# A change to a kernel

A Trainium2 kernel in raw Bass. Each change is traced through the code before it is run; then its result is given, and at the end why.

## The inputs

From the reference program:

~~~python
kernel_name = 'mk_dlrm_tower_d1_rec_r8_637d7f'
~~~

The reference program's inputs, by name, type and shape:

~~~text
dense_ctx: float32 [512, 16]
ids: int32 [512, 27]
tbl_0: float32 [1250, 128]
tbl_1: float32 [1000, 128]
tbl_2: float32 [1000, 128]
tbl_3: float32 [1250, 128]
tbl_4: float32 [12500, 128]
tbl_5: float32 [12500, 128]
tbl_6: float32 [1250, 128]
tbl_7: float32 [125000, 128]
tbl_8: float32 [1000, 128]
tbl_9: float32 [12500, 128]
tbl_10: float32 [1250, 128]
tbl_11: float32 [1250, 128]
tbl_12: float32 [1000, 128]
tbl_13: float32 [1250, 128]
tbl_14: float32 [12500, 128]
tbl_15: float32 [1000, 128]
tbl_16: float32 [12500, 128]
tbl_17: float32 [1000, 128]
tbl_18: float32 [1000, 128]
tbl_19: float32 [1250, 128]
tbl_20: float32 [1250, 128]
tbl_21: float32 [12500, 128]
tbl_22: float32 [1000, 128]
tbl_23: float32 [1000, 128]
tbl_24: float32 [1250, 128]
tbl_25: float32 [1000, 128]
tbl_26: float32 [12500, 128]
W_top1: float32 [367, 512]
b_top1: float32 [512]
W_top2: float32 [512, 256]
b_top2: float32 [256]
W_top3: float32 [256, 1]
~~~

## The kernel

This version passes the check below.

~~~python
from contextlib import ExitStack
import concourse.bass as bass
from concourse import mybir
F32 = mybir.dt.float32
F32R = mybir.dt.float32r
I32 = mybir.dt.int32
ALU = mybir.AluOpType
ACT = mybir.ActivationFunctionType
B, F, D = 512, 27, 128
DENSE, H1, H2 = 16, 512, 256
P = 128
STRIP = 32
BANK = 512
M1, M2 = H1 // P, H2 // P
TILES = [(b, P) for b in range(0, B, P)]
TP = 125
TP_EVEN = TP // 16 * 16
FOUND = [(1, 0, 8), (2, 0, 8), (8, 0, 8), (12, 0, 8), (15, 0, 8), (17, 0, 8), (18, 0, 8), (22, 0, 8), (23, 0,
         8), (25, 0, 8), (0, 128, 10), (3, 128, 10)]
JOBS = [(s0, B - s0) for _, s0, _ in FOUND]
CHUNKS = [c for _, _, c in FOUND]
MOST = max(CHUNKS)
NEEDED = [len([1 for s0, _ in JOBS if s0 <= b0]) for b0, _ in TILES]
MARK_SIZE = 1024
def chunks(n):
    return 1 << (MARK_SIZE // n).bit_length() - 1
UNITS = [(j, c, c + chunks(n)) for j, (_, n) in enumerate(JOBS) for c in range(0, CHUNKS[j], chunks(n))]
def units_of(j):
    return [u for u in UNITS if u[0] == j]
HALF = [units_of(j)[(len(units_of(j)) + 1) // 2][1] for j in range(len(JOBS))]
def chunks_in(j, h):
    return (0, HALF[j]) if h == 0 else (HALF[j], CHUNKS[j])
def units_in(j, h):
    return [u for u in units_of(j) if (u[1] >= HALF[j]) == bool(h)]
BY_ACT = [u for u in UNITS if u[0] >= 1 and u[2] == CHUNKS[u[0]]]
BY_DVE = [u for u in UNITS if u not in BY_ACT]
MB = 8
MARK_BUFS, RAW_BUFS, SPLIT_BUFS, ROW_BUFS = MB, 3, 3, 2
IDS_BANKS, AWAY_BUFS = 3, 2
def through(units, j):
    return len([u for u in units if u[0] <= j])
def lows(j):
    return 2 * j + 1
PLACES = [f for f in range(F) if f not in [x for x, _, _ in FOUND]] + [f for f, _, _ in FOUND[::-1]]
def place_of(j):
    return F - 1 - j
N_GATHERED = [F - n for n in NEEDED]
SLOTS = max(N_GATHERED)
AT_ID = [sum(N_GATHERED[:i]) for i in range(len(TILES))]
PER_BANK = BANK // P
F_PITCH = -(-F // PER_BANK) * PER_BANK
GROUPS = [[range(g, min(g + PER_BANK, ng)) for g in range(0, ng, PER_BANK)] for ng in N_GATHERED]
RING_BANKS = 3
K_STEPS = (F - 1) // 2
PAIRS = F * K_STEPS
BLOCKS = -(-(PAIRS + DENSE) // P)
PAIRS_IN = [min(P, PAIRS - c * P) for c in range(BLOCKS)]
K_IN = [min(P, PAIRS + DENSE - c * P) for c in range(BLOCKS)]
DENSE_AT = PAIRS_IN[-1]
EARLY = P // K_STEPS + 1
MIDDLE = 2 * P // K_STEPS + 1
WARM_FIRST = 5
WARM_SECOND = 0
GRAM_PARTS = 4
ORDER = """
find 0 0, find 0 1, find 1 0, find 1 1, turn 0 0, find 2 0, find 2 1, find 3 0, find 3 1, find 4 0
turn 0 1, find 4 1, turn 0 2, find 5 0, turn 0 3, find 5 1, turn 0 4, find 6 0, find 6 1, find 7 0
find 7 1, turn 1 0, find 8 0, find 8 1, find 9 0, turn 1 1, find 9 1, find 10 0, turn 1 2, turn 1 3
find 10 1, gram 0 0, gram 0 1, find 11 0, gram 0 2, gram 0 3, find 11 1, turn 2 0, turn 2 1, gram 1 0
gram 1 1, gram 1 2, pairs 0 0, pairs 0 1, turn 2 2, pairs 0 2, gram 1 3, turn 2 3, l1 0 0, l1 0 1
l1 0 2, l1 0 3, l1 0 4, gram 2 0, gram 2 1, gram 2 2, pairs 1 0, turn 3 0, pairs 1 1, pairs 1 2
l2 0 0, l2 0 1, gram 2 3, l3 0, l1 1 0, turn 3 1, l1 1 1, l1 1 2, l1 1 3, l1 1 4, l2 1 0, pairs 2 0
l2 1 1, pairs 2 1, pairs 2 2, turn 3 2, l3 1, l1 2 0, turn 3 3, l1 2 1, gram 3 0, gram 3 1, l1 2 2
l1 2 3, l1 2 4, gram 3 2, gram 3 3, l2 2 0, l2 2 1, pairs 3 0, pairs 3 1, l3 2, pairs 3 2, l1 3 0
l1 3 1, l1 3 2, l1 3 3, l1 3 4, l2 3 0, l2 3 1, l3 3
"""
def steps():
    words = [w.split() for w in ORDER.replace("\n", ",").split(",") if w.strip()]
    return [(kind, *(int(n) for n in at)) for kind, *at in words]
STEPS = steps()
PACE = """
8 marks_used 1, 10 marks_used 3, 12 marks_used 6, 14 marks_used 8, 16 marks_used 10, 18 marks_used 13
20 marks_used 15, 22 marks_used 18, 24 marks_used 20, 26 turned 4, 28 marks_used 25, 30 marks_used 27
32 marks_used 30, 34 turned 6, 36 marks_used 35, 38 marks_used 38, 40 turned 9, 42 gram_part 2
44 gram_part 3, 46 marks_used 50, 48 gram_part 5, 50 products 2, 52 l1_done 1, 54 gram_part 7, 56 paired 6
58 products 3, 60 l1_done 7
"""
def paces():
    rows = [w.split() for w in PACE.replace("\n", ",").split(",") if w.strip()]
    return {int(gather): (of, int(value)) for gather, of, value in rows}
def takes(step):
    kind, i, *part = step
    if kind == "find":
        return [(kind, i)] if part[0] == 0 else []
    if kind in ("l1", "l2"):
        return [(kind, i, m) for m in range(M1 if kind == "l1" else M2)] if part[0] == 0 else []
    return [] if kind == "gram" else [step]
RING = [use for s in STEPS for use in takes(s)]
MOVED = [s for s in STEPS if s[0] == "turn" or s[0] == "find" and s[2] == 1]
TURNS = [s for s in STEPS if s[0] == "turn"]
def in_ring(moved):
    return RING.index(moved[:2] if moved[0] == "find" else moved)
LAST_OF = [max(e for e, s in enumerate(MOVED)
               if (s[1] <= i if s[0] == "turn" else JOBS[s[1]][0] <= TILES[i][0])) for i in range(len(TILES))]
FIRST_RING = max(in_ring(s) for s in MOVED[:LAST_OF[0] + 1]) + 1
LAST_OF[0] = max(e for e, s in enumerate(MOVED) if in_ring(s) < FIRST_RING)
LATE_RING = len([use for s in STEPS[:STEPS.index(("find", len(JOBS) - 1, 1))] for use in takes(s)])
def ring_at(use):
    e = RING.index(use)
    if e >= LATE_RING:
        at = (e - LATE_RING) % (IDS_BANKS + RING_BANKS)
        return RING_BANKS + 2 + at if at < IDS_BANKS else at - IDS_BANKS
    return e % (RING_BANKS + 2 if e < FIRST_RING else RING_BANKS)
def marks_order():
    made, used, before = 0, 0, []
    for s in STEPS:
        n = min(len(UNITS), used + MARK_BUFS)
        before.append(UNITS[made:n])
        made = max(made, n)
        if s[0] == "find":
            used += len(units_in(s[1], s[2]))
    return before
def build(nc, ids, found_ids, tables, w1, w2, small, denseT, out):
    ctx = ExitStack()
    with ctx:
        def sb(name, shape, dt=F32):
            return ctx.enter_context(nc.sbuf_tensor(name, shape, dt))
        def pb(name, shape):
            return ctx.enter_context(nc.psum_tensor(name, shape, F32))
        def sem(name):
            return ctx.enter_context(nc.semaphore(name))
        ids_sb = sb("ids_sb", [P, sum(N_GATHERED)], I32)
        rows = sb("rows", [P, ROW_BUFS, SLOTS, D])
        rowsT = sb("rowsT", [P, B, F_PITCH])
        rowsT_f = rowsT[:, :, :].rearrange("p b f -> p f b")
        raw = sb("raw", [TP, RAW_BUFS, MOST * D])
        high = sb("high", [TP, SPLIT_BUFS, MOST * D], F32R)
        low = sb("low", [TP, SPLIT_BUFS, MOST * D], F32R)
        fids = sb("fids", [len(FOUND), B], I32)
        fids_r = sb("fids_r", [P, B], F32R)
        pick = sb("pick", [P, len(FOUND), P], F32R)
        row_no_i = {c: sb(f"row_no_i{c}", [P, c], I32) for c in sorted(set(CHUNKS))}
        row_no = {c: sb(f"row_no{c}", [P, c]) for c in sorted(set(CHUNKS))}
        away = sb("away", [TP, AWAY_BUFS, MARK_SIZE])
        marks = sb("marks", [TP, MARK_BUFS, MARK_SIZE], F32R)
        gram = sb("gram", [P, F + K_STEPS, STRIP])
        pairs = sb("pairs", [P, F, K_STEPS])
        pairs_flat = pairs[:, :, :].rearrange("p a k -> p (a k)")
        zT = sb("zT", [P, BLOCKS, B])
        w1_sb = sb("w1_sb", [P, BLOCKS, H1])
        w2_sb = sb("w2_sb", [P, M1, H2])
        small_sb = sb("small_sb", [P, M1 + M2 + M2])
        b1_sb, b2_sb, w3_sb = small_sb[:, 0:M1], small_sb[:, M1:M1 + M2], small_sb[:, M1 + M2:]
        h1T = sb("h1T", [P, M1, P])
        h2T = sb("h2T", [P, M2, P])
        y_sb = sb("y_sb", [1, B])
        ident = sb("ident", [P, P])
        still = sb("still", [P, P])
        ring = pb("ring", [P, RING_BANKS, BANK])
        ids_ps = pb("ids_ps", [P, IDS_BANKS, BANK])
        gram_ps = pb("gram_ps", [P, STRIP, STRIP])
        ids_in = sem("ids_in")
        fids_in = sem("fids_in")
        first_half_in = [sem(f"first_half_in{h}") for h in range(2)]
        raw_in = [sem(f"raw_in{r}") for r in range(RAW_BUFS)]
        w1_in = sem("w1_in")
        w2_in = sem("w2_in")
        small_in = sem("small_in")
        dense_in = sem("dense_in")
        still_ready = sem("still_ready")
        ident_zero = sem("ident_zero")
        ident_ready = sem("ident_ready")
        row_no_made = sem("row_no_made")
        row_no_ready = sem("row_no_ready")
        gram_cleared = sem("gram_cleared")
        pick_ready = sem("pick_ready")
        fids_cleared = sem("fids_cleared")
        fids_ready = sem("fids_ready")
        row_in = [[sem(f"row_in{r}_{s}") for s in range(SLOTS)] for r in range(ROW_BUFS)]
        high_ready = sem("high_ready")
        low_ready = sem("low_ready")
        spread = sem("spread")
        first_marked = sem("first_marked")
        marked = sem("marked")
        marked_too = sem("marked_too")
        away_ready = sem("away_ready")
        marks_used = sem("marks_used")
        turned = sem("turned")
        taken = sem("taken")
        products = sem("products")
        gram_part = sem("gram_part")
        regrouped = sem("regrouped")
        repeated = sem("repeated")
        early_ready = sem("early_ready")
        middle_ready = sem("middle_ready")
        late_ready = sem("late_ready")
        paired = sem("paired")
        z_ready = sem("z_ready")
        z_ready_too = sem("z_ready_too")
        l1_done = sem("l1_done")
        h1_ready = sem("h1_ready")
        l2_done = sem("l2_done")
        h2_ready = sem("h2_ready")
        h2_ready_too = sem("h2_ready_too")
        l3_done = sem("l3_done")
        y_ready = sem("y_ready")
        out_done = sem("out_done")
        def ring_bank(use):
            at = ring_at(use)
            if at < RING_BANKS:
                return ring[:, at, :]
            if at >= RING_BANKS + 2:
                return ids_ps[:, at - RING_BANKS - 2, :]
            at = (at - RING_BANKS) * STRIP // 2
            return gram_ps[:, at:at + STRIP // 2, :].rearrange("p g j -> p (g j)")
        def mark_of(unit, c):
            n = JOBS[unit[0]][1]
            return marks[:, UNITS.index(unit) % MARK_BUFS, (c - unit[1]) * n:(c - unit[1] + 1) * n]
        def marks_of(unit):
            j, c0, c1 = unit
            return marks[:, UNITS.index(unit) % MARK_BUFS, 0:(c1 - c0) * JOBS[j][1]].rearrange(
                "p (c b) -> p c b", c=c1 - c0)
        def window(n, a0, a1):
            flat = gram[0:n, :, :].rearrange("p j i -> p (j i)")
            start = flat[:, (a0 + 1) * STRIP + a0:]
            return bass.AP(start.tensor, start.offset,
                           [list(start.ap[0]), [STRIP + 1, a1 - a0], [STRIP, K_STEPS]])
        block = ctx.enter_context(nc.Block())
        @block.sync
        def _(sp):
            sp.dma_start(ids_sb[:, :], ids).then_inc(ids_in, 16)
            for k, (f, _, c) in enumerate(FOUND):
                if k >= RAW_BUFS:
                    sp.wait_ge(low_ready, lows(k - RAW_BUFS))
                    if k == RAW_BUFS:
                        sp.wait_ge(marks_used, len(units_in(0, 0)))
                whole = tables[f].rearrange("(p r) d -> p (r d)", r=c)
                if k == 0:
                    for h in range(2):
                        d0, d1 = (x * D for x in chunks_in(k, h))
                        for p0, p1 in ((0, TP_EVEN), (TP_EVEN, TP)):
                            sp.dma_start(raw[p0:p1, k, d0:d1], whole[p0:p1, d0:d1]).then_inc(first_half_in[h], 16)
                else:
                    for p0, p1 in ((0, TP_EVEN), (TP_EVEN, TP)):
                        sp.dma_start(raw[p0:p1, k % RAW_BUFS, 0:c * D],
                                     whole[p0:p1, :]).then_inc(raw_in[k % RAW_BUFS], 16)
                if k == 1:
                    sp.dma_start(small_sb[:, :], small).then_inc(small_in, 16)
                if k == 4:
                    sp.dma_start(zT[DENSE_AT:DENSE_AT + DENSE, BLOCKS - 1, :], denseT).then_inc(dense_in, 16)
                if 4 <= k < 4 + BLOCKS:
                    c = k - 4
                    whole_16 = K_IN[c] // 16 * 16
                    for p0, p1 in ((0, whole_16), (whole_16, K_IN[c])):
                        if p1 > p0:
                            sp.dma_start(w1_sb[p0:p1, c, :], w1[c * P + p0:c * P + p1, :]).then_inc(w1_in, 16)
                if k == 4 + BLOCKS:
                    sp.dma_start(w2_sb[:, :, :], w2.rearrange("(m p) n -> p m n", p=P)).then_inc(w2_in, 16)
            sp.wait_ge(y_ready, len(TILES))
            sp.dma_start(out, y_sb[:, :]).then_inc(out_done, 16)
            sp.wait_ge(out_done, 16)
        @block.gpsimd
        def _(pool):
            nc.gpsimd.memset(still[:, :], 0.0).then_inc(still_ready, 1)
            nc.gpsimd.memset(ident[:, :], 0.0).then_inc(ident_zero, 1)
            pool.wait_ge(ident_zero, 1)
            nc.gpsimd.affine_select(out=ident[:, :], in_=ident[:, :], compare_op=ALU.not_equal, fill=1.0,
                                    base=0, pattern=[[-1, P]], channel_multiplier=1).then_inc(ident_ready, 1)
            for c in row_no_i:
                nc.gpsimd.iota(row_no_i[c][:, :], pattern=[[1, c]], base=0,
                               channel_multiplier=c).then_inc(row_no_made, 1)
            for i, (_, n) in enumerate(TILES):
                if i == 0:
                    pool.wait_ge(ids_in, 16)
                for s in range(N_GATHERED[i]):
                    if i >= ROW_BUFS and s % PER_BANK == 0:
                        pool.wait_ge(turned, TURNS.index(("turn", i - ROW_BUFS, s // PER_BANK)) + 1)
                    of, value = paces().get(AT_ID[i] + s, ("", 0))
                    if of == "marks_used":
                        pool.wait_ge(marks_used, value)
                    if of == "turned":
                        pool.wait_ge(turned, value)
                    if of == "l1_done":
                        pool.wait_ge(l1_done, value)
                    if of == "paired":
                        pool.wait_ge(paired, value)
                    if of == "gram_part":
                        pool.wait_ge(gram_part, value)
                    if of == "products":
                        pool.wait_ge(products, value)
                    nc.gpsimd.indirect_dma_start(
                        out=rows[0:n, i % ROW_BUFS, s, :], out_offset=None, in_=tables[PLACES[s]],
                        in_offset=bass.IndirectOffsetOnAxis(ap=ids_sb[0:n, AT_ID[i] + s:AT_ID[i] + s + 1], axis=0),
                    ).then_inc(row_in[i % ROW_BUFS][s], 16)
        @block.tensor
        def _(pe):
            def use_ring(use):
                at = RING.index(use)
                held = [x for x in RING[:at] if ring_at(x) == ring_at(use)]
                if held:
                    kind, i, *part = held[-1]
                    if kind == "pairs":
                        wait_z(i, part[0])
                    elif kind == "l1":
                        pe.wait_ge(h1_ready, M1 * i + part[0] + 1)
                    elif kind == "l2":
                        wait_h2(i, part[0])
                    elif kind == "l3":
                        pe.wait_ge(y_ready, i + 1)
                    else:
                        pe.wait_ge(taken, MOVED.index(("find", i, 1) if kind == "find" else held[-1]) + 1)
                return ring_bank(use)
            def wait_z(i, c):
                if c == 1:
                    pe.wait_ge(z_ready_too, i + 1)
                else:
                    pe.wait_ge(z_ready, 2 * i + c // 2 + 1)
            def wait_h2(i, m):
                pe.wait_ge(h2_ready_too if m else h2_ready, i + 1)
            def spread_ids(j):
                b0, n = JOBS[j]
                if j >= IDS_BANKS:
                    pe.wait_ge(marked, through(BY_DVE, j - IDS_BANKS))
                if j - IDS_BANKS >= 1:
                    pe.wait_ge(away_ready, j - IDS_BANKS)
                if j == IDS_BANKS:
                    pe.wait_ge(pick_ready, 2)
                nc.tensor.matmul(ids_ps[:, j % IDS_BANKS, 0:n], pick[:, j, :], fids_r[:, b0:b0 + n],
                                 start=True, stop=True).then_inc(spread, 1)
            def warm(times, bank):
                for _ in range(times):
                    nc.tensor.matmul(bank[:, 0:P], still[:, :], still[:, :], start=True, stop=True)
            pe.wait_ge(still_ready, 1)
            warm(WARM_FIRST, ring[:, 0, :])
            pe.wait_ge(fids_ready, 1)
            pe.wait_ge(pick_ready, 1)
            for j in range(IDS_BANKS):
                spread_ids(j)
            warm(WARM_SECOND, ring[:, 0, :])
            pe.wait_ge(ident_ready, 1)
            pe.wait_ge(gram_cleared, 1)
            for step in STEPS:
                kind, i = step[:2]
                if kind == "find":
                    _, n = JOBS[i]
                    half = step[2]
                    bank = use_ring(("find", i)) if half == 0 else ring_bank(("find", i))
                    if (i, half) == (0, 0):
                        pe.wait_ge(first_half_in[0], 32)
                    else:
                        pe.wait_ge(low_ready, lows(i) - 1 + half)
                    for unit in units_in(i, half):
                        _, c0, c1 = unit
                        if c1 == CHUNKS[i] and i + IDS_BANKS < len(JOBS):
                            spread_ids(i + IDS_BANKS)
                        if unit in BY_ACT:
                            pe.wait_ge(marked_too, BY_ACT.index(unit) + 1)
                        elif unit == UNITS[0]:
                            pe.wait_ge(first_marked, 1)
                        else:
                            pe.wait_ge(marked, BY_DVE.index(unit) + 1)
                        for c in range(c0, c1):
                            if unit == UNITS[0] and c == c0 + 1:
                                pe.wait_ge(marked, 1)
                            if (i, half) == (0, 0):
                                last = nc.tensor.matmul(bank[:, 0:n], raw[:, 0, c * D:(c + 1) * D],
                                                        mark_of(unit, c).bitcast(F32), start=c == 0, stop=False)
                                continue
                            for part in (high, low):
                                last = nc.tensor.matmul(
                                    bank[:, 0:n], part[:, i % SPLIT_BUFS, c * D:(c + 1) * D], mark_of(unit, c),
                                    start=c == 0 and part is high, stop=c == CHUNKS[i] - 1 and part is low)
                        last.then_inc(marks_used, 1)
                elif kind == "turn":
                    n = TILES[i][1]
                    bank = use_ring(step)
                    for m, s in enumerate(GROUPS[i][step[2]]):
                        pe.wait_ge(row_in[i % ROW_BUFS][s], 16 * (i // ROW_BUFS + 1))
                        last = nc.tensor.transpose(bank[:, m * n:(m + 1) * n],
                                                   rows[0:n, i % ROW_BUFS, s, :], ident[0:n, 0:n])
                    last.then_inc(turned, 1)
                elif kind == "gram":
                    b0, n = TILES[i]
                    part = step[2]
                    if part == 0:
                        pe.wait_ge(taken, LAST_OF[i] + 1)
                        if i >= 1:
                            pe.wait_ge(regrouped, 2 * i)
                    for g in range(part * STRIP // GRAM_PARTS, (part + 1) * STRIP // GRAM_PARTS):
                        for s in range(n // STRIP):
                            places = rowsT[:, b0 + s * STRIP + g, 0:F]
                            last = nc.tensor.matmul(gram_ps[s * STRIP:s * STRIP + F, g, 0:F], places, places,
                                                    start=True, stop=True)
                    last.then_inc(products if part == GRAM_PARTS - 1 else gram_part, 1)
                elif kind == "pairs":
                    n = TILES[i][1]
                    bank = use_ring(step)
                    c = step[2]
                    if c == 0:
                        pe.wait_ge(early_ready, i + 1)
                    elif c == 1:
                        pe.wait_ge(middle_ready, i + 1)
                    else:
                        pe.wait_ge(late_ready, i + 1)
                    nc.tensor.transpose(bank[0:PAIRS_IN[c], 0:n], pairs_flat[0:n, c * P:c * P + PAIRS_IN[c]],
                                        ident[0:n, 0:n]).then_inc(paired, 1)
                elif kind == "l1":
                    b0, n = TILES[i]
                    part = step[2]
                    if part == 0:
                        if i == 0:
                            pe.wait_ge(w1_in, 16 * (BLOCKS + 1))
                            pe.wait_ge(dense_in, 16)
                        banks = [use_ring(use) for use in takes(step)]
                        wait_z(i, 0)
                        for m in range(M1):
                            nc.tensor.matmul(banks[m][:, 0:n], w1_sb[0:K_IN[0], 0, m * P:(m + 1) * P],
                                             zT[0:K_IN[0], 0, b0:b0 + n], start=True, stop=False)
                    else:
                        m = part - 1
                        for c in range(1, BLOCKS):
                            if m == 0:
                                wait_z(i, c)
                            last = nc.tensor.matmul(ring_bank(("l1", i, m))[:, 0:n],
                                                    w1_sb[0:K_IN[c], c, m * P:(m + 1) * P],
                                                    zT[0:K_IN[c], c, b0:b0 + n],
                                                    start=False, stop=c == BLOCKS - 1)
                        last.then_inc(l1_done, 1)
                elif kind == "l2":
                    n = TILES[i][1]
                    half = step[2]
                    if i == 0 and half == 0:
                        pe.wait_ge(w2_in, 16)
                    if half == 0:
                        banks = [use_ring(use) for use in takes(step)]
                    else:
                        banks = [ring_bank(("l2", i, m)) for m in range(M2)]
                    for c in range(half * M1 // 2, (half + 1) * M1 // 2):
                        pe.wait_ge(h1_ready, M1 * i + c + 1)
                        for m in range(M2):
                            last = nc.tensor.matmul(banks[m][:, 0:n], w2_sb[:, c, m * P:(m + 1) * P],
                                                    h1T[:, c, 0:n], start=c == 0, stop=c == M1 - 1)
                            if c == M1 - 1:
                                last.then_inc(l2_done, 1)
                elif kind == "l3":
                    n = TILES[i][1]
                    bank = use_ring(step)
                    for c in range(M2):
                        wait_h2(i, c)
                        last = nc.tensor.matmul(bank[0:1, 0:n], w3_sb[:, c:c + 1], h2T[:, c, 0:n],
                                                start=c == 0, stop=c == M2 - 1)
                    last.then_inc(l3_done, 1)
        @block.vector
        def _(dve):
            def pick_for(j0, j1):
                nc.vector.tensor_copy(pick[:, j0:j1, :], ident[:, j0:j1].rearrange("p (k o) -> p k o", o=1)
                                      .to_broadcast([P, j1 - j0, P])).then_inc(pick_ready, 1)
            nc.vector.memset(gram_ps[:, :, :], 0.0).then_inc(gram_cleared, 1)
            nc.vector.memset(fids_r[:, :].bitcast(F32), 0.0).then_inc(fids_cleared, 1)
            dve.wait_ge(ident_ready, 1)
            pick_for(0, IDS_BANKS)
            dve.wait_ge(fids_cleared, 1)
            dve.wait_ge(fids_in, 16)
            nc.vector.tensor_copy(fids_r[0:len(FOUND), :], fids[:, :]).then_inc(fids_ready, 1)
            dve.wait_ge(row_no_made, len(row_no))
            for c in row_no:
                nc.vector.tensor_copy(row_no[c][:, :], row_no_i[c][:, :]).then_inc(row_no_ready, 1)
            dve.wait_ge(row_no_ready, len(row_no))
            def subtract(j, h):
                dve.wait_ge(high_ready, j + 1)
                d0, d1 = (x * D for x in chunks_in(j, h))
                nc.vector.tensor_tensor(low[:, j % SPLIT_BUFS, d0:d1], raw[:, j % RAW_BUFS, d0:d1],
                                        high[:, j % SPLIT_BUFS, d0:d1].bitcast(F32),
                                        ALU.subtract).then_inc(low_ready, 1)
            def mark(unit):
                j, c0, c1 = unit
                n = JOBS[j][1]
                u = UNITS.index(unit)
                if c0 == 0:
                    dve.wait_ge(spread, j + 1)
                    if j >= 1:
                        dve.wait_ge(away_ready, j)
                if u >= MARK_BUFS:
                    dve.wait_ge(marks_used, u - MARK_BUFS + 1)
                if u == 0:
                    nc.vector.tensor_tensor(mark_of(unit, 0), ids_ps[0:TP, 0, 0:n],
                                            row_no[CHUNKS[j]][0:TP, 0:1].to_broadcast([TP, n]),
                                            ALU.is_equal).then_inc(first_marked, 1)
                    c0 = 1
                which = row_no[CHUNKS[j]][0:TP, c0:c1].rearrange("p (c o) -> p c o", o=1)
                index = ids_ps[0:TP, j % IDS_BANKS, 0:n].rearrange("p (o b) -> p o b", o=1)
                nc.vector.tensor_tensor(marks_of(unit)[:, c0 - c1:, :], index.to_broadcast([TP, c1 - c0, n]),
                                        which.to_broadcast([TP, c1 - c0, n]), ALU.is_equal).then_inc(marked, 1)
                if c0 in (0, HALF[j]) and (j, c0) != (0, 0):
                    subtract(j, int(c0 != 0))
                if u == 1:
                    pick_for(IDS_BANKS, len(FOUND))
            for step, units in zip(STEPS, marks_order()):
                kind, i, *more = step
                for unit in units:
                    if unit in BY_DVE:
                        mark(unit)
                if kind == "gram" and more[0] == GRAM_PARTS - 1:
                    n = TILES[i][1]
                    dve.wait_ge(products, i + 1)
                    if i >= 1:
                        dve.wait_ge(late_ready, i)
                        dve.wait_ge(paired, BLOCKS * i)
                    for j0, j1 in ((0, K_STEPS), (K_STEPS, F)):
                        nc.vector.transpose(gram[0:n, j0:j1, :], gram_ps[0:n, :, j0:j1].rearrange("p s j -> p j s"),
                                            ).then_inc(regrouped, 1)
                    dve.wait_ge(regrouped, 2 * i + 2)
                    nc.vector.tensor_copy(pairs[0:n, 0:EARLY, :], window(n, 0, EARLY)).then_inc(early_ready, 1)
                    dve.wait_ge(repeated, i + 1)
                    nc.vector.tensor_copy(pairs[0:n, EARLY:MIDDLE, :],
                                          window(n, EARLY, MIDDLE)).then_inc(middle_ready, 1)
                elif kind == "pairs":
                    b0, n = TILES[i]
                    c = more[0]
                    if c != 1:
                        dve.wait_ge(paired, BLOCKS * i + c + 1)
                        nc.vector.tensor_copy(zT[0:PAIRS_IN[c], c, b0:b0 + n],
                                              ring_bank(step)[0:PAIRS_IN[c], 0:n]).then_inc(z_ready, 1)
                elif kind == "l2" and more[0] == 1:
                    n = TILES[i][1]
                    if i == 0:
                        dve.wait_ge(small_in, 16)
                    dve.wait_ge(l2_done, M2 * i + 2)
                    nc.vector.tensor_scalar(h2T[:, 1, 0:n], ring_bank(("l2", i, 1))[:, 0:n], b2_sb[:, 1:2], 0.0,
                                            ALU.add, ALU.max).then_inc(h2_ready_too, 1)
        @block.scalar
        def _(act):
            nc.scalar.dma_start(fids[:, :], found_ids).then_inc(fids_in, 16)
            act.wait_ge(ident_ready, 1)
            nc.scalar.activation(h2T[:, 0, 0:1], ident[:, 0:1], ACT.Abs)
            def split(k):
                if k >= RAW_BUFS:
                    act.wait_ge(raw_in[k % RAW_BUFS], 32 * (k // RAW_BUFS + (k % RAW_BUFS > 0)))
                else:
                    act.wait_ge(raw_in[k], 32)
                if k >= SPLIT_BUFS:
                    act.wait_ge(marks_used, through(UNITS, k - SPLIT_BUFS))
                nc.scalar.copy(high[:, k % SPLIT_BUFS, 0:CHUNKS[k] * D],
                               raw[:, k % RAW_BUFS, 0:CHUNKS[k] * D]).then_inc(high_ready, 1)
            def distances(unit):
                j, c0, c1 = unit
                n = JOBS[j][1]
                if j == 1:
                    act.wait_ge(row_no_ready, len(row_no))
                act.wait_ge(spread, j + 1)
                if j - AWAY_BUFS >= 1:
                    act.wait_ge(marked_too, j - AWAY_BUFS)
                for c in range(c0, c1):
                    last = nc.scalar.activation(away[:, j % AWAY_BUFS, (c - c0) * n:(c - c0 + 1) * n],
                                                ids_ps[0:TP, j % IDS_BANKS, 0:n],
                                                ACT.Abs, bias=row_no[CHUNKS[j]][0:TP, c:c + 1], scale=-1.0)
                last.then_inc(away_ready, 1)
            def mark(unit):
                j, c0, c1 = unit
                n = JOBS[j][1]
                u = UNITS.index(unit)
                act.wait_ge(away_ready, j)
                if u >= MARK_BUFS:
                    act.wait_ge(marks_used, u - MARK_BUFS + 1)
                nc.scalar.activation(marks[:, u % MARK_BUFS, 0:(c1 - c0) * n],
                                     away[:, j % AWAY_BUFS, 0:(c1 - c0) * n], ACT.Relu, bias=1.0, scale=-1.0).then_inc(marked_too, 1)
            distances(BY_ACT[0])
            act.wait_ge(first_half_in[1], 32)
            nc.scalar.copy(high[:, 0, HALF[0] * D:CHUNKS[0] * D],
                           raw[:, 0, HALF[0] * D:CHUNKS[0] * D]).then_inc(high_ready, 1)
            mark(BY_ACT[0])
            distances(BY_ACT[1])
            turns = 0
            for step, units in zip(STEPS, marks_order()):
                kind, i = step[:2]
                for unit in units:
                    if unit[1] == 0 and unit[0] + 1 < SPLIT_BUFS:
                        split(unit[0] + 1)
                if kind == "find" and step[2] == 1:
                    b0, n = JOBS[i]
                    if i + 3 < len(JOBS):
                        distances(BY_ACT[i + 2])
                    act.wait_ge(marks_used, through(UNITS, i))
                    nc.scalar.copy(rowsT_f[:, place_of(i), b0:b0 + n],
                                   ring_bank(("find", i))[:, 0:n]).then_inc(taken, 1)
                    if i + 2 < len(JOBS):
                        mark(BY_ACT[i + 1])
                    if i + SPLIT_BUFS < len(JOBS):
                        split(i + SPLIT_BUFS)
                elif kind == "turn":
                    b0, n = TILES[i]
                    group = GROUPS[i][step[2]]
                    turns += 1
                    act.wait_ge(turned, turns)
                    src = ring_bank(step)[:, 0:len(group) * n]
                    nc.scalar.copy(rowsT[:, b0:b0 + n, group[0]:group[-1] + 1],
                                   src.rearrange("p (f b) -> p b f", b=n)).then_inc(taken, 1)
                elif kind == "gram" and step[2] == GRAM_PARTS - 1:
                    n = TILES[i][1]
                    act.wait_ge(regrouped, 2 * i + 1)
                    nc.scalar.copy(gram[0:n, F:F + K_STEPS, K_STEPS:F],
                                   gram[0:n, 0:K_STEPS, K_STEPS:F]).then_inc(repeated, 1)
                    act.wait_ge(repeated, i + 1)
                    act.wait_ge(regrouped, 2 * i + 2)
                    nc.scalar.copy(pairs[0:n, MIDDLE:F, :], window(n, MIDDLE, F)).then_inc(late_ready, 1)
                elif kind == "pairs" and step[2] == 1:
                    b0, n = TILES[i]
                    act.wait_ge(paired, BLOCKS * i + 2)
                    nc.scalar.copy(zT[0:PAIRS_IN[1], 1, b0:b0 + n],
                                   ring_bank(step)[0:PAIRS_IN[1], 0:n]).then_inc(z_ready_too, 1)
                elif kind == "l1" and step[2] > 0:
                    n = TILES[i][1]
                    m = step[2] - 1
                    if i == 0 and m == 0:
                        act.wait_ge(small_in, 16)
                    act.wait_ge(l1_done, M1 * i + m + 1)
                    nc.scalar.activation(h1T[:, m, 0:n], ring_bank(("l1", i, m))[:, 0:n], ACT.Relu,
                                         bias=b1_sb[:, m:m + 1]).then_inc(h1_ready, 1)
                elif kind == "l2" and step[2] == 1:
                    n = TILES[i][1]
                    act.wait_ge(l2_done, M2 * i + 1)
                    nc.scalar.activation(h2T[:, 0, 0:n], ring_bank(("l2", i, 0))[:, 0:n], ACT.Relu,
                                         bias=b2_sb[:, 0:1]).then_inc(h2_ready, 1)
                elif kind == "l3":
                    b0, n = TILES[i]
                    act.wait_ge(l3_done, i + 1)
                    nc.scalar.copy(y_sb[0:1, b0:b0 + n], ring_bank(step)[0:1, 0:n]).then_inc(y_ready, 1)
def kernel(**inputs):
    import concourse.bacc as bacc
    import numpy as np
    from concourse.bass_utils import run_bass_kernel_spmd
    order = []
    for a in range(F):
        for k in range(1, K_STEPS + 1):
            low, high = sorted((PLACES[a], PLACES[(a + k) % F]))
            order.append(high * (high - 1) // 2 + low)
    order += range(PAIRS, PAIRS + DENSE)
    ids = np.asarray(inputs["ids"])
    w1 = np.asarray(inputs["W_top1"])
    b1, b2, w3 = (np.asarray(inputs[n]) for n in ("b_top1", "b_top2", "W_top3"))
    arrays = {
        "ids": np.concatenate([ids[b0:b0 + n, PLACES[:ng]] for (b0, n), ng in zip(TILES, N_GATHERED)], axis=1),
        "found_ids": np.ascontiguousarray(ids[:, [f for f, _, _ in FOUND]].T),
        **{f"tbl_{f}": np.asarray(inputs[f"tbl_{f}"]) for f in range(F)},
        "w1": np.ascontiguousarray(w1[order]),
        "w2": np.asarray(inputs["W_top2"]),
        "small": np.concatenate([x.reshape(-1, P).T for x in (b1, b2, w3)], axis=1),
        "denseT": np.ascontiguousarray(np.asarray(inputs["dense_ctx"]).T),
    }
    nc = bacc.Bacc("TRN2", target_bir_lowering=False, num_devices=1)
    at = {n: nc.dram_tensor(n, a.shape, mybir.dt.from_np(a.dtype), kind="ExternalInput").ap()
          for n, a in arrays.items()}
    out = nc.dram_tensor("y", (1, B), F32, kind="ExternalOutput").ap()
    build(nc, at["ids"], at["found_ids"], [at[f"tbl_{f}"] for f in range(F)],
          at["w1"], at["w2"], at["small"], at["denseT"], out)
    result = run_bass_kernel_spmd(nc, [arrays], core_ids=[0])
    return result.results[0]["y"].reshape(B, 1)
~~~

## The check

Each version is built for the chip and then run in the instruction-level simulator with its race detector on. The run must end, and the outputs must be finite and agree with the reference within bounds. A version can fail by a data race, a semaphore race, a deadlock, NaN or inf, wrong values, a read of memory that it has not written, or a refusal by the build. The simulator fills memory that was never written with NaN and refuses most reads of bytes that still belong to an earlier tile.

## Change 1, to the kernel above

~~~diff
--- before.py
+++ after.py
@@ -48,7 +48,17 @@
 SLOTS = max(N_GATHERED)
 AT_ID = [sum(N_GATHERED[:i]) for i in range(len(TILES))]
 PER_BANK = BANK // P
-F_PITCH = -(-F // PER_BANK) * PER_BANK
+WIDTH = [4, 4, 4, 4]
+GROUPS_IN = [1 << (BANK // (w * F)).bit_length() - 1 for w in WIDTH]
+GRAM_PARTS = [STRIP // g for g in GROUPS_IN]
+GRAM_BANKS = 2
+def part_no(i, part):
+    return sum(GRAM_PARTS[:i]) + part
+def parts_through(quarters):
+    i, q = divmod(quarters, 4)
+    return sum(GRAM_PARTS[:i]) + (q * GRAM_PARTS[i] // 4 if q else 0)
+def is_last(i, part):
+    return part == GRAM_PARTS[i] - 1
 GROUPS = [[range(g, min(g + PER_BANK, ng)) for g in range(0, ng, PER_BANK)] for ng in N_GATHERED]
 RING_BANKS = 3
 K_STEPS = (F - 1) // 2
@@ -61,7 +71,6 @@
 MIDDLE = 2 * P // K_STEPS + 1
 WARM_FIRST = 5
 WARM_SECOND = 0
-GRAM_PARTS = 4
 ORDER = """
 find 0 0, find 0 1, find 1 0, find 1 1, turn 0 0, find 2 0, find 2 1, find 3 0, find 3 1, find 4 0
 turn 0 1, find 4 1, turn 0 2, find 5 0, turn 0 3, find 5 1, turn 0 4, find 6 0, find 6 1, find 7 0
@@ -76,14 +85,20 @@
 """
 def steps():
     words = [w.split() for w in ORDER.replace("\n", ",").split(",") if w.strip()]
-    return [(kind, *(int(n) for n in at)) for kind, *at in words]
+    out = []
+    for kind, *at in words:
+        at = [int(n) for n in at]
+        if kind == "gram":
+            n = GRAM_PARTS[at[0]]
+            out += [(kind, at[0], part) for part in range(at[1] * n // 4, (at[1] + 1) * n // 4)]
+        else:
+            out.append((kind, *at))
+    return out
 STEPS = steps()
 PACE = """
 8 marks_used 1, 10 marks_used 3, 12 marks_used 6, 14 marks_used 8, 16 marks_used 10, 18 marks_used 13
 20 marks_used 15, 22 marks_used 18, 24 marks_used 20, 26 turned 4, 28 marks_used 25, 30 marks_used 27
-32 marks_used 30, 34 turned 6, 36 marks_used 35, 38 marks_used 38, 40 turned 9, 42 gram_part 2
-44 gram_part 3, 46 marks_used 50, 48 gram_part 5, 50 products 2, 52 l1_done 1, 54 gram_part 7, 56 paired 6
-58 products 3, 60 l1_done 7
+32 marks_used 30, 34 turned 6, 36 marks_used 35, 38 marks_used 38, 40 turned 9
 """
 def paces():
     rows = [w.split() for w in PACE.replace("\n", ",").split(",") if w.strip()]
@@ -131,8 +146,7 @@
             return ctx.enter_context(nc.semaphore(name))
         ids_sb = sb("ids_sb", [P, sum(N_GATHERED)], I32)
         rows = sb("rows", [P, ROW_BUFS, SLOTS, D])
-        rowsT = sb("rowsT", [P, B, F_PITCH])
-        rowsT_f = rowsT[:, :, :].rearrange("p b f -> p f b")
+        rowsT = sb("rowsT", [P, len(TILES), P + 1, F])
         raw = sb("raw", [TP, RAW_BUFS, MOST * D])
         high = sb("high", [TP, SPLIT_BUFS, MOST * D], F32R)
         low = sb("low", [TP, SPLIT_BUFS, MOST * D], F32R)
@@ -143,6 +157,7 @@
         row_no = {c: sb(f"row_no{c}", [P, c]) for c in sorted(set(CHUNKS))}
         away = sb("away", [TP, AWAY_BUFS, MARK_SIZE])
         marks = sb("marks", [TP, MARK_BUFS, MARK_SIZE], F32R)
+        blocks = sb("blocks", [P, STRIP, F])
         gram = sb("gram", [P, F + K_STEPS, STRIP])
         pairs = sb("pairs", [P, F, K_STEPS])
         pairs_flat = pairs[:, :, :].rearrange("p a k -> p (a k)")
@@ -158,7 +173,7 @@
         still = sb("still", [P, P])
         ring = pb("ring", [P, RING_BANKS, BANK])
         ids_ps = pb("ids_ps", [P, IDS_BANKS, BANK])
-        gram_ps = pb("gram_ps", [P, STRIP, STRIP])
+        gram_ps = pb("gram_ps", [P, GRAM_BANKS, BANK])
         ids_in = sem("ids_in")
         fids_in = sem("fids_in")
         first_half_in = [sem(f"first_half_in{h}") for h in range(2)]
@@ -172,7 +187,7 @@
         ident_ready = sem("ident_ready")
         row_no_made = sem("row_no_made")
         row_no_ready = sem("row_no_ready")
-        gram_cleared = sem("gram_cleared")
+        edges_ready = sem("edges_ready")
         pick_ready = sem("pick_ready")
         fids_cleared = sem("fids_cleared")
         fids_ready = sem("fids_ready")
@@ -187,8 +202,9 @@
         marks_used = sem("marks_used")
         turned = sem("turned")
         taken = sem("taken")
-        products = sem("products")
         gram_part = sem("gram_part")
+        staged = sem("staged")
+        staged_too = sem("staged_too")
         regrouped = sem("regrouped")
         repeated = sem("repeated")
         early_ready = sem("early_ready")
@@ -211,8 +227,7 @@
                 return ring[:, at, :]
             if at >= RING_BANKS + 2:
                 return ids_ps[:, at - RING_BANKS - 2, :]
-            at = (at - RING_BANKS) * STRIP // 2
-            return gram_ps[:, at:at + STRIP // 2, :].rearrange("p g j -> p (g j)")
+            return gram_ps[:, at - RING_BANKS, :]
         def mark_of(unit, c):
             n = JOBS[unit[0]][1]
             return marks[:, UNITS.index(unit) % MARK_BUFS, (c - unit[1]) * n:(c - unit[1] + 1) * n]
@@ -225,6 +240,19 @@
             start = flat[:, (a0 + 1) * STRIP + a0:]
             return bass.AP(start.tensor, start.offset,
                            [list(start.ap[0]), [STRIP + 1, a1 - a0], [STRIP, K_STEPS]])
+        def samples(i, first, n):
+            flat = rowsT[:, i, :, :].rearrange("p b f -> p (b f)")
+            start = flat[:, first * F:]
+            return bass.AP(start.tensor, start.offset, [list(start.ap[0]), [STRIP * F, WIDTH[i]], [1, n]])
+        def diagonal(i, part, strip, strips):
+            per, w = GROUPS_IN[i], WIDTH[i]
+            rows_of = slice(strip * STRIP, (strip + strips) * STRIP)
+            bank = gram_ps[rows_of, part_no(i, part) % GRAM_BANKS, 0:per * w * F]
+            at = strip % w * F
+            return (blocks[rows_of, part * per:(part + 1) * per, :],
+                    bank.rearrange("p (g m) -> p g m", g=per)[:, :, at:at + F])
+        def strips_of(i, half):
+            return [(2 * half, 2)] if WIDTH[i] == 1 else [(2 * half, 1), (2 * half + 1, 1)]
         block = ctx.enter_context(nc.Block())
         @block.sync
         def _(sp):
@@ -266,6 +294,7 @@
             pool.wait_ge(ident_zero, 1)
             nc.gpsimd.affine_select(out=ident[:, :], in_=ident[:, :], compare_op=ALU.not_equal, fill=1.0,
                                     base=0, pattern=[[-1, P]], channel_multiplier=1).then_inc(ident_ready, 1)
+            nc.gpsimd.memset(rowsT[:, :, P, 0:STRIP - F], 0.0).then_inc(edges_ready, 1)
             for c in row_no_i:
                 nc.gpsimd.iota(row_no_i[c][:, :], pattern=[[1, c]], base=0,
                                channel_multiplier=c).then_inc(row_no_made, 1)
@@ -284,10 +313,8 @@
                         pool.wait_ge(l1_done, value)
                     if of == "paired":
                         pool.wait_ge(paired, value)
-                    if of == "gram_part":
-                        pool.wait_ge(gram_part, value)
-                    if of == "products":
-                        pool.wait_ge(products, value)
+                    if of == "quarter":
+                        pool.wait_ge(gram_part, parts_through(value))
                     nc.gpsimd.indirect_dma_start(
                         out=rows[0:n, i % ROW_BUFS, s, :], out_offset=None, in_=tables[PLACES[s]],
                         in_offset=bass.IndirectOffsetOnAxis(ap=ids_sb[0:n, AT_ID[i] + s:AT_ID[i] + s + 1], axis=0),
@@ -338,7 +365,6 @@
                 spread_ids(j)
             warm(WARM_SECOND, ring[:, 0, :])
             pe.wait_ge(ident_ready, 1)
-            pe.wait_ge(gram_cleared, 1)
             for step in STEPS:
                 kind, i = step[:2]
                 if kind == "find":
@@ -380,18 +406,23 @@
                                                    rows[0:n, i % ROW_BUFS, s, :], ident[0:n, 0:n])
                     last.then_inc(turned, 1)
                 elif kind == "gram":
-                    b0, n = TILES[i]
                     part = step[2]
+                    w, per = WIDTH[i], GROUPS_IN[i]
+                    number = part_no(i, part)
                     if part == 0:
                         pe.wait_ge(taken, LAST_OF[i] + 1)
-                        if i >= 1:
-                            pe.wait_ge(regrouped, 2 * i)
-                    for g in range(part * STRIP // GRAM_PARTS, (part + 1) * STRIP // GRAM_PARTS):
-                        for s in range(n // STRIP):
-                            places = rowsT[:, b0 + s * STRIP + g, 0:F]
-                            last = nc.tensor.matmul(gram_ps[s * STRIP:s * STRIP + F, g, 0:F], places, places,
-                                                    start=True, stop=True)
-                    last.then_inc(products if part == GRAM_PARTS - 1 else gram_part, 1)
+                        if i == 0:
+                            pe.wait_ge(edges_ready, 1)
+                    if number >= GRAM_BANKS:
+                        pe.wait_ge(staged, number - GRAM_BANKS + 1)
+                        pe.wait_ge(staged_too, number - GRAM_BANKS + 1)
+                    for g in range(per):
+                        for s in range(0, P // STRIP, w):
+                            first = s * STRIP + part * per + g
+                            last = nc.tensor.matmul(
+                                gram_ps[s * STRIP:(s + w) * STRIP, number % GRAM_BANKS, g * w * F:(g + 1) * w * F],
+                                samples(i, first, STRIP), samples(i, first, F), start=True, stop=True)
+                    last.then_inc(gram_part, 1)
                 elif kind == "pairs":
                     n = TILES[i][1]
                     bank = use_ring(step)
@@ -455,7 +486,6 @@
             def pick_for(j0, j1):
                 nc.vector.tensor_copy(pick[:, j0:j1, :], ident[:, j0:j1].rearrange("p (k o) -> p k o", o=1)
                                       .to_broadcast([P, j1 - j0, P])).then_inc(pick_ready, 1)
-            nc.vector.memset(gram_ps[:, :, :], 0.0).then_inc(gram_cleared, 1)
             nc.vector.memset(fids_r[:, :].bitcast(F32), 0.0).then_inc(fids_cleared, 1)
             dve.wait_ge(ident_ready, 1)
             pick_for(0, IDS_BANKS)
@@ -500,14 +530,22 @@
                 for unit in units:
                     if unit in BY_DVE:
                         mark(unit)
-                if kind == "gram" and more[0] == GRAM_PARTS - 1:
-                    n = TILES[i][1]
-                    dve.wait_ge(products, i + 1)
+                if kind == "gram":
+                    number = part_no(i, more[0])
+                    dve.wait_ge(gram_part, number + 1)
+                    for strip, strips in strips_of(i, 0):
+                        to, of = diagonal(i, more[0], strip, strips)
+                        last = nc.vector.tensor_copy(to, of)
+                    last.then_inc(staged, 1)
+                if kind == "gram" and is_last(*step[1:]):
+                    n = TILES[i][1]
+                    dve.wait_ge(staged, number + 1)
+                    dve.wait_ge(staged_too, number + 1)
                     if i >= 1:
                         dve.wait_ge(late_ready, i)
                         dve.wait_ge(paired, BLOCKS * i)
                     for j0, j1 in ((0, K_STEPS), (K_STEPS, F)):
-                        nc.vector.transpose(gram[0:n, j0:j1, :], gram_ps[0:n, :, j0:j1].rearrange("p s j -> p j s"),
+                        nc.vector.transpose(gram[0:n, j0:j1, :], blocks[0:n, :, j0:j1].rearrange("p s j -> p j s"),
                                             ).then_inc(regrouped, 1)
                     dve.wait_ge(regrouped, 2 * i + 2)
                     nc.vector.tensor_copy(pairs[0:n, 0:EARLY, :], window(n, 0, EARLY)).then_inc(early_ready, 1)
@@ -581,8 +619,8 @@
                     if i + 3 < len(JOBS):
                         distances(BY_ACT[i + 2])
                     act.wait_ge(marks_used, through(UNITS, i))
-                    nc.scalar.copy(rowsT_f[:, place_of(i), b0:b0 + n],
-                                   ring_bank(("find", i))[:, 0:n]).then_inc(taken, 1)
+                    nc.scalar.copy(rowsT[:, b0 // P:, 0:P, place_of(i)],
+                                   ring_bank(("find", i))[:, 0:n].rearrange("p (t b) -> p t b", b=P)).then_inc(taken, 1)
                     if i + 2 < len(JOBS):
                         mark(BY_ACT[i + 1])
                     if i + SPLIT_BUFS < len(JOBS):
@@ -593,10 +631,20 @@
                     turns += 1
                     act.wait_ge(turned, turns)
                     src = ring_bank(step)[:, 0:len(group) * n]
-                    nc.scalar.copy(rowsT[:, b0:b0 + n, group[0]:group[-1] + 1],
+                    nc.scalar.copy(rowsT[:, i, 0:n, group[0]:group[-1] + 1],
                                    src.rearrange("p (f b) -> p b f", b=n)).then_inc(taken, 1)
-                elif kind == "gram" and step[2] == GRAM_PARTS - 1:
-                    n = TILES[i][1]
+                elif kind == "gram":
+                    n = TILES[i][1]
+                    number = part_no(i, step[2])
+                    act.wait_ge(gram_part, number + 1)
+                    if i >= 1 and step[2] == 0:
+                        act.wait_ge(regrouped, 2 * i)
+                    for strip, strips in strips_of(i, 1):
+                        to, of = diagonal(i, step[2], strip, strips)
+                        last = nc.scalar.copy(to, of)
+                    last.then_inc(staged_too, 1)
+                    if not is_last(i, step[2]):
+                        continue
                     act.wait_ge(regrouped, 2 * i + 1)
                     nc.scalar.copy(gram[0:n, F:F + K_STEPS, K_STEPS:F],
                                    gram[0:n, 0:K_STEPS, K_STEPS:F]).then_inc(repeated, 1)
~~~

### Trace

1. Hunks in order.
- Constants: `F_PITCH` goes; `WIDTH`, `GROUPS_IN`, list `GRAM_PARTS`, `GRAM_BANKS` and helpers arrive.
- `steps()` expands each gram quarter into parts; `PACE` loses its entries after gather 40.
- `rowsT` becomes `[P, 4, 129, 27]`; new SBUF `blocks`; `gram_ps` becomes `[P, 2, 512]`.
- Semaphores: `gram_cleared` and `products` go; `edges_ready`, `staged`, `staged_too` arrive.
- `ring_bank` indexing; new `samples`, `diagonal`, `strips_of`.
- Pool: edge memset; pace branches renamed.
- PE: wide gram matmuls with new waits.
- DVE: PSUM memset gone; strips copied per part; transposes read `blocks`.
- ACT: find and turn copies use the new layout; strips copied per part.

2. Constants. 512 // (4·27) = 4, so `GROUPS_IN` is 4 and `GRAM_PARTS` is 8 per tile, 32 parts in all. A part fills 4·4·27 = 432 floats, within a 512-float bank. Quarter q expands to parts 2q and 2q+1, so `gram 0 0` becomes parts 0 and 1, and quarter 3 becomes 6 and 7. `takes` returns `[]` for gram, so `RING`, `MOVED`, `LATE_RING` and `LAST_OF` are unchanged. `marks_order` appends once per step, so both zips stay aligned; extra gram steps add empty lists.

3. Space. PSUM: 3 + 3 + 2 = 8 banks. SBUF per partition: `rowsT` drops from 57344 to 4·129·27·4 = 55728 bytes and `blocks` adds 3456, a growth of 1840. The sum by hand is about 203348 bytes: `rowsT` 55728, raw/high/low 46080, `marks` 32768, `rows` 17408, `away` 8192, and the rest about 43 KB. The Trainium skill gives roughly 208 KiB (212992) usable. Over 9 KB is left, so it fits.

4. Matmul operands. For part 7, g = 3, `first` = 31. `samples(i, 31, 32)` starts at 31·27 = 837, with steps [864, 4] and [1, 32]. The stationary operand has 4·32 = 128 columns, the moving one 4·27 = 108, and the output is `gram_ps[0:128, bank, 324:432]`, 108 columns. The partition step is copied from `start.ap[0]`; later dims stay inside a tile row of 129·27 = 3483 elements. The largest index is 837 + 2592 + 31 = 3460, in bounds.

5. Does the 32-wide stationary read touch unwritten bytes? Each sample overruns by 5 elements into the next. Sample 127 overruns into 3456..3460, row 128, elements 0..4. Pool writes `rowsT[:, :, P, 0:STRIP - F]`, exactly those five in all four tiles, and PE waits `edges_ready` before tile 0. Other overruns land in the same tile, covered by `pe.wait_ge(taken, LAST_OF[i] + 1)`. ACT writes only rows 0:P, so the memset overlaps no ACT write. Closed; output rows 27..31 of a strip are finite products.

6. New `rowsT` writers. A find with b0 = 0, n = 512 writes `[P, 4, 128]` from a source rearranged to t = 4. Jobs 10 and 11 have b0 = 128, n = 384, so `rowsT[:, 1:, 0:P, place]` and t = 3 match. Turns write `rowsT[:, i, 0:128, group]`. Tile 0 has 17 gathered places (0..16), so places 15 and 16 come from its turns while jobs 10 and 11 touch only tiles 1 to 3. No overlap with the PE's read of tile 0.

7. Values. Partition s·32+f of the product is sample `first + 32s`, feature f. `diagonal` takes columns `g*108 + s*27 ..+27` for strip s, the matching sample, into `blocks[strip rows, part*4+g, :]`. That equals the old `gram_ps[s*32+f, g, 0:F]`. The transpose uses the same `"p s j -> p j s"` view, so `gram` receives the same layout. All 32 groups × 27 columns are written before the transposes.

8. Banks 3 and 4 of the ring are the two `gram_ps` banks, as before (16·32 = 512). Early ring users are all taken by `LAST_OF[0]`; late `ring_at` returns only ids or ring banks. Removing the memset leaves no unwritten read: every gram matmul has `start=True` and writes all 128 partitions of its 108 columns, and the strip copies do not read columns 432..511. Several `start=True` groups in one bank each finish in one matmul, so cleared bits lose nothing.

9. Bank reuse. Part 0 uses bank 0, part 1 bank 1, part 2 bank 0 after `staged` ≥ 1 and `staged_too` ≥ 1; part 31 waits for 30, meaning part 29 was copied by both engines. The increment sits on the second copy of each engine; does it cover the first? The Trainium skill's PSUM page calls the ScalarE and VectorE queues strict FIFO, and the second copy's completion follows the first. Closed.

10. Do DVE and ACT collide in one bank? DVE reads strips 0 and 1 (partitions 0..63), ACT strips 2 and 3 (64..127). The PSUM page says accesses in different quadrants of a bank may coincide. PE writes the other bank. Closed. Copy starts at 0, 32, 64, 96 are quadrant starts, and both engines may read PSUM.

11. `blocks` reuse between tiles. ACT at part 0 of tile i ≥ 1 waits `regrouped` ≥ 2i, after both earlier transposes. DVE itself waited `regrouped` ≥ 2i before its pair copies, so its later writes follow. Before the transposes DVE waits both `staged` and `staged_too` at number+1 (8, 16, 24, 32). Read and write are ordered.

12. Deadlock. At the last part ACT issues its copies and `staged_too` before waiting `regrouped`; DVE waits `staged_too`, transposes, then waits `repeated`, which ACT sends after the first transpose. No cycle. DVE also needs `paired` 3i: `pairs 0 2` precedes `gram 1 3`, `pairs 1 2` precedes `gram 2 3`, and pairs 2 precede gram 3. Between quarters PE runs `find 11 0`; its marks depend on finds before that step, and `high` for job 11 comes from ACT's step `find 8 1`. Every new wait points to the same or an earlier step. ACT's `continue` skips only the tile tail.

13. Pace. Removed waits were on gathers 42 to 60. Row slots stay protected by `turned` waits per group: gather 47 waits 6, gather 59 waits 9. Each `row_in` semaphore is reused only after its earlier turn. The 22 gathers after 40 may issue back to back; the code shows no correctness dependence on spacing. The branch for `quarter` is simply unused. No leftover reference to `products`, `gram_cleared`, `rowsT_f` or `F_PITCH` remains.

14. Builder risk: 3-D matmul operands (4×32, 4×27) against a 2-D 108-column output. Element counts agree and the skill describes operands as step/count dims; the builder's own shape test is not printed, a small residual risk.

15. No fault is established. The riskiest new access is the stationary read past sample 127, closed by the edge memset and `pe.wait_ge(edges_ready, 1)`; bank reuse closes on the two `staged` waits. The forecast is a pass.

Verdict before the run: it passes the check (chance of passing: 85 in 100).

### Result

The version was refused by the build.

~~~text
AssertionError: matmul: the stationary operand (lhsT) lowers to [[13932, 128], [864, 4], [1, 32]], which must be a [K, M] pattern with exactly one free dimension (got 3 dims including the partition dim); slice or rearrange lhsT so its free dims merge (the compiler back end: "RHS AP can only have one free dimension")
  line 702, in kernel: build(nc, at["ids"], at["found_ids"], [at[f"tbl_{f}"] for f in range(F)],
  line 322, in build: @block.tensor
  line 422, in _: last = nc.tensor.matmul(
~~~

## Trying a fix

Step 14 weighed the operand shapes, but not this rule. The stationary [[13932, 128], [864, 4], [1, 32]] comes from `samples(i, first, STRIP)`: 864 = 32·27 separates samples of neighbouring strips, 13932 = 4·129·27 is the `rowsT` row, so 4 and 32 cannot merge.

~~~diff
--- before.py
+++ after.py
@@ -147,5 +147,5 @@
         ids_sb = sb("ids_sb", [P, sum(N_GATHERED)], I32)
         rows = sb("rows", [P, ROW_BUFS, SLOTS, D])
-        rowsT = sb("rowsT", [P, len(TILES), P + 1, F])
+        rowsT = sb("rowsT", [P, len(TILES), STRIP, P // STRIP, STRIP])
         raw = sb("raw", [TP, RAW_BUFS, MOST * D])
         high = sb("high", [TP, SPLIT_BUFS, MOST * D], F32R)
@@ -169,5 +169,5 @@
         h1T = sb("h1T", [P, M1, P])
         h2T = sb("h2T", [P, M2, P])
-        y_sb = sb("y_sb", [1, B])
+        y_sb = fids[0:1, :].bitcast(F32)
         ident = sb("ident", [P, P])
         still = sb("still", [P, P])
@@ -241,8 +241,6 @@
             return bass.AP(start.tensor, start.offset,
                            [list(start.ap[0]), [STRIP + 1, a1 - a0], [STRIP, K_STEPS]])
-        def samples(i, first, n):
-            flat = rowsT[:, i, :, :].rearrange("p b f -> p (b f)")
-            start = flat[:, first * F:]
-            return bass.AP(start.tensor, start.offset, [list(start.ap[0]), [STRIP * F, WIDTH[i]], [1, n]])
+        def samples(i, at, strip, n):
+            return rowsT[:, i, at, strip:strip + WIDTH[i], 0:n]
         def diagonal(i, part, strip, strips):
             per, w = GROUPS_IN[i], WIDTH[i]
@@ -295,5 +293,6 @@
             nc.gpsimd.affine_select(out=ident[:, :], in_=ident[:, :], compare_op=ALU.not_equal, fill=1.0,
                                     base=0, pattern=[[-1, P]], channel_multiplier=1).then_inc(ident_ready, 1)
-            nc.gpsimd.memset(rowsT[:, :, P, 0:STRIP - F], 0.0).then_inc(edges_ready, 1)
+            edges = rowsT[:, :, :, :, :].rearrange("p t g s f -> p (t g s) f")
+            nc.gpsimd.memset(edges[:, :, F:STRIP], 0.0).then_inc(edges_ready, 1)
             for c in row_no_i:
                 nc.gpsimd.iota(row_no_i[c][:, :], pattern=[[1, c]], base=0,
@@ -419,8 +418,9 @@
                     for g in range(per):
                         for s in range(0, P // STRIP, w):
-                            first = s * STRIP + part * per + g
+                            at = part * per + g
                             last = nc.tensor.matmul(
                                 gram_ps[s * STRIP:(s + w) * STRIP, number % GRAM_BANKS, g * w * F:(g + 1) * w * F],
-                                samples(i, first, STRIP), samples(i, first, F), start=True, stop=True)
+                                samples(i, at, s, STRIP).rearrange("p s f -> p (s f)"),
+                                samples(i, at, s, F), start=True, stop=True)
                     last.then_inc(gram_part, 1)
                 elif kind == "pairs":
@@ -609,4 +609,5 @@
             mark(BY_ACT[0])
             distances(BY_ACT[1])
+            act.wait_ge(edges_ready, 1)
             turns = 0
             for step, units in zip(STEPS, marks_order()):
@@ -620,6 +621,7 @@
                         distances(BY_ACT[i + 2])
                     act.wait_ge(marks_used, through(UNITS, i))
-                    nc.scalar.copy(rowsT[:, b0 // P:, 0:P, place_of(i)],
-                                   ring_bank(("find", i))[:, 0:n].rearrange("p (t b) -> p t b", b=P)).then_inc(taken, 1)
+                    nc.scalar.copy(rowsT[:, b0 // P:, :, :, place_of(i)].rearrange("p t g s -> p t s g"),
+                                   ring_bank(("find", i))[:, 0:n].rearrange(
+                                       "p (t s g) -> p t s g", s=P // STRIP, g=STRIP)).then_inc(taken, 1)
                     if i + 2 < len(JOBS):
                         mark(BY_ACT[i + 1])
@@ -632,6 +634,6 @@
                     act.wait_ge(turned, turns)
                     src = ring_bank(step)[:, 0:len(group) * n]
-                    nc.scalar.copy(rowsT[:, i, 0:n, group[0]:group[-1] + 1],
-                                   src.rearrange("p (f b) -> p b f", b=n)).then_inc(taken, 1)
+                    nc.scalar.copy(rowsT[:, i, :, :, group[0]:group[-1] + 1].rearrange("p g s f -> p s g f"),
+                                   src.rearrange("p (f s g) -> p s g f", s=n // STRIP, g=STRIP)).then_inc(taken, 1)
                 elif kind == "gram":
                     n = TILES[i][1]
~~~

Strips become adjacent at pitch 32, so the stationary merges to [1, 128]; each product keeps its place. Pool clears all padding before ACT writes. `rowsT` grows to 65536 bytes; sharing `fids` with `y_sb` saves 2048, leaving about 211108 of 212992. That reuse is ordered through `fids_ready` and `l3_done`. Residual risks are the builder's view of copies with three free dimensions, the moving operand's 4×27 shape and the thin space margin. Chance of passing: 77 in 100.

The patched version passed the check.

The run confirms that the merged stationary operand and the thinner space margin are accepted; the patched version was not run on a chip. The patch cures the fault for the check. "leaving about 211108 of 212992" is false: about 211108 bytes are used, about 1,700 left. Wide products stay. ACT's wait on `edges_ready` adds more order than needed: Pool and ACT write different bytes, and PE already waits. No run tested that line alone.

## Why change 1 failed

The message supplies the rule that the stationary operand must be a [K, M] pattern with exactly one free dimension. The two free dims here, 4 and 32, would merge only where the outer step equals the inner step times the inner count. Before the change each gram matmul took `rowsT[:, b0 + s * STRIP + g, 0:F]`, the places of a single sample and so one contiguous run. The moving operand may keep two free dims: the build accepted it so in the patched version.

On a chip. The build refuses this version, so no program exists and nothing reaches a chip.

The trace in hindsight. Step 14 went wrong, and steps 4 and 15 missed the fault. What step 4 states holds, but it wrote down the stationary operand's steps and did not ask whether they merge. Step 14 saw the open point, "3-D matmul operands (4×32, 4×27)", but called it "a small residual risk" and treated the stationary and moving operands alike. Step 15 then named the read past sample 127 as the riskiest new access, where the shape of that same operand was what the build refused, and its forecast of a pass was false.

The printed code gave a sign: every stationary operand of the passing kernel has one free dim, for instance `w1_sb[0:K_IN[0], 0, m * P:(m + 1) * P]`. The one with two free dims was new with this change.

Step 13 miscounts: 62 gathers are numbered 0 to 61, so 21 follow gather 40, not 22. That does not affect the verdict. The space sum in step 3 recounts to the same 203348 bytes.

To carry over. When a change builds a matmul's stationary operand from strided blocks, check that its free dims merge into one (outer step = inner step × inner count). The moving operand is a separate question: in this case two free dims were accepted there.
